# A change to a kernel

A Trainium2 kernel in Tile. Each change is traced through the code before it is run; then its result is given, and at the end why.

## The inputs

From the reference program:

~~~python
kernel_name = 'mk_flamingo_gated_d2_seqx_r2_d0c4ad'
~~~

The reference program's inputs, by name, type and shape:

~~~text
x: float32 [4, 1024, 1024]
ctx_2048: float32 [4, 1024, 1024]
g_xattn: float32 [2]
g_ffn: float32 [2]
L0_ffn_weight: float32 [1024, 1024]
L0_ffn_norm_weight: float32 [1024]
L1_ffn_router_w: float32 [1024, 8]
L1_ffn_Wa: float32 [8, 1024, 128]
L1_ffn_Wb: float32 [8, 128, 1024]
~~~

## The kernel

This version passes the check below. Parts that the changes do not touch are left out, as marked.

~~~python
import math
from contextlib import ExitStack
import concourse.bass as bass
import concourse.tile as tile
from concourse import bass_isa, mybir
from concourse.masks import make_identity, make_upper_triangular
from concourse._compat import with_exitstack
F32 = mybir.dt.float32
BF16 = mybir.dt.bfloat16
I32 = mybir.dt.int32
U32 = mybir.dt.uint32
AF = mybir.ActivationFunctionType
ALU = mybir.AluOpType
AX = mybir.AxisListType
RED = bass_isa.ReduceOp
PSUM = bass.MemoryType.PSUM
DRAM = bass.MemoryType.DRAM
P = 128
D = 1024
NB = D // P
HALF = 512
NE = 8
TOP_K = 2
NC = NE * NE
ORDERED = {
    mybir.EngineType.PE, mybir.EngineType.DVE, mybir.EngineType.Activation, mybir.EngineType.Pool,
}
W_COL, K_COL, B_COL, XW = D, D + 2, D + 3, D + 4
LN_EPS = 1e-5
# ... lines 30 to 44 stand in the diff
    tc: tile.TileContext,
    x: bass.AP,
    media: bass.AP,
# ... lines 48 to 54 stand in the diff
    wb: bass.AP,
    out: bass.AP,
):
    nc = tc.nc
    B, S, _ = x.shape
    NT = B * S // P
    TPB = S // P
    xr = x.rearrange("b (t p) d -> (b t) p d", p=P)
    mr = media.rearrange("b (t p) d -> (b t) p d", p=P)
    vr = values.rearrange("(t p) d -> t p d", p=P)
    const = ctx.enter_context(tc.tile_pool(name="const", bufs=1))
    small = ctx.enter_context(tc.tile_pool(name="small", bufs=4))
    dram = ctx.enter_context(tc.tile_pool(name="dram", bufs=1, space=DRAM))
    ident = const.tile([P, P], F32, name="ident")
    make_identity(nc, ident)
    ident16 = const.tile([P, P], BF16, name="ident16")
    make_identity(nc, ident16)
    neg_half = const.tile([P, 1], F32, name="neg_half")
    nc.gpsimd.memset(neg_half, -0.5)
    half_c = const.tile([P, 1], F32, name="half_c")
    nc.gpsimd.memset(half_c, 0.5)
    neg_magic = const.tile([P, 1], F32, name="neg_magic")
    nc.gpsimd.memset(neg_magic, -MAGIC)
    gates = const.tile([P, 4], F32, name="gates")
    nc.sync.dma_start(gates[:, 0:2], g_xattn.partition_broadcast(P))
    nc.sync.dma_start(gates[:, 2:4], g_ffn.partition_broadcast(P))
    tg = const.tile([P, 4], F32, name="tg")
    nc.scalar.activation(tg, gates, AF.Tanh)
    tg_x0, tg_x1, tg_f0, tg_f1 = (tg[:, i : i + 1] for i in range(4))
    gamma_sb = const.tile([P, D], F32, name="gamma_sb")
    nc.sync.dma_start(gamma_sb, gamma.partition_broadcast(P))
    mean_all = const.tile([P, NT], F32, name="mean_all")
    a_all = const.tile([P, NT], F32, name="a_all")
    amax_all = const.tile([P, NT], F32, name="amax_all")
    w0T = const.tile([P, NB, D], BF16, name="w0T")
    w_scale = const.tile([P, 1], F32, name="w_scale")
    NTOK = NT * P
# ... lines 92 to 94 left out
    list_dram = dram.tile([NROW + 1, P], I32, name="lists")
    x1_dram = [dram.tile([P, D], F32, name=f"x1_{t}", tag=f"x1_{t}") for t in range(NT)]
    def power(dst, src, exponent):
        nc.gpsimd.tensor_tensor(dst, src, exponent, ALU.pow)
    def mean_var(src, name):
        st = small.tile([P, 2, 6], F32, tag="st", name=f"st_{name}")
        for j in range(2):
            nc.vector.bn_stats(st[:, j, :], src[:, j * HALF : (j + 1) * HALF])
        mv = small.tile([P, 2], F32, tag="mv", name=f"mv_{name}")
        nc.vector.bn_aggr(mv, st.rearrange("p a b -> p (a b)"))
        return mv
    def rsqrt_var(mv, name):
        ve = small.tile([P, 1], F32, tag="ve", name=f"ve_{name}")
        nc.vector.tensor_scalar(ve, mv[:, 1:2], LN_EPS, None, ALU.add)
        rstd = small.tile([P, 1], F32, tag="rstd", name=f"rstd_{name}")
        power(rstd, ve, neg_half)
        return rstd
    def normalize(dst, src, mv, rstd, name, scale=1.0):
        if scale != 1.0:
            k = small.tile([P, 1], F32, tag="lnk", name=f"lnk_{name}")
            nc.vector.tensor_scalar(k, rstd, scale, None, ALU.mult)
        else:
            k = rstd
# ... lines 118 to 239 stand in the diff
            nc.gpsimd.partition_all_reduce(tot_all, tot, P, RED.add)
            nc.vector.tensor_scalar(
                w_scale, tot_all, 1.0 / (D * D), SCALE_EPS, ALU.mult, ALU.max
            )
            nc.vector.reciprocal(w_inv, w_scale)
        def ternary_block(j):
# ... lines 246 to 279 stand in the diff
    nc.gpsimd.partition_all_reduce(a_scale, rowmax, P, RED.max)
    nc.vector.tensor_scalar(a_scale, a_scale, SCALE_EPS, None, ALU.max)
    to_q = const.tile([P, 1], F32, name="to_q")
    nc.vector.reciprocal(to_q, a_scale)
    nc.vector.tensor_scalar(to_q, to_q, QP, None, ALU.mult)
    aq_all = const.tile([P, NT], F32, name="aq_all")
    nc.vector.tensor_scalar(aq_all, a_all, to_q, None, ALU.mult)
    f0_scale = const.tile([P, 1], F32, name="f0_scale")
    nc.vector.tensor_scalar(f0_scale, a_scale, 1.0 / QP, w_scale, ALU.mult, ALU.mult)
    nc.vector.tensor_tensor(f0_scale, f0_scale, tg_f0, ALU.mult)
    before = const.tile([P, P], BF16, name="before")
    make_upper_triangular(nc, before, 1.0, diag=False)
    ones16 = const.tile([P, P], BF16, name="ones16")
    nc.gpsimd.memset(ones16, 1.0)
    class_i = const.tile([P, NC], I32, name="class_i")
    nc.gpsimd.iota(class_i, pattern=[[1, NC]], base=0, channel_multiplier=0)
    class_f = const.tile([P, NC], F32, name="class_f")
    nc.vector.tensor_copy(class_f, class_i)
    token = const.tile([P, NT], I32, name="token")
    nc.gpsimd.iota(token, pattern=[[P, NT]], base=0, channel_multiplier=1)
    seen = const.tile([P, NC], BF16, name="seen")
    nc.gpsimd.memset(seen, 0.0)
    wts = ctx.enter_context(tc.tile_pool(name="wts", bufs=1))
# ... lines 303 to 305 left out
    w2 = s2.enter_context(tc.tile_pool(name="w2", bufs=2))
    ps_s = s2.enter_context(tc.tile_pool(name="ps_s", bufs=2, space=PSUM))
    ps_t = s2.enter_context(tc.tile_pool(name="ps_t2", bufs=1, space=PSUM))
    ps_v = s2.enter_context(tc.tile_pool(name="ps_v", bufs=2, space=PSUM))
    ps_a = s2.enter_context(tc.tile_pool(name="ps_a", bufs=1, space=PSUM))
    nowhere = w2.tile([P, NROW], I32, tag="sq", name="nowhere")
# ... lines 312 to 320 left out
    def load_rows(t):
        xs[t] = w2.tile([P, XW], F32, tag="x", name=f"y_{t}", bufs=6)
        nc.sync.dma_start(xs[t][:, 0:D], x1_dram[t])
    def load_keys(t):
        kvs[t] = w2.tile([P, D], F32, tag="kv", name=f"kv_{t}")
        nc.sync.dma_start(kvs[t], mr[t])
    def load_values(t):
        vTs[t] = w2.tile([P, NB, P], F32, tag="vT", name=f"vT_{t}")
        nc.sync.dma_start(vTs[t].rearrange("p k j -> p (k j)"), vr[t])
# ... lines 330 to 333 left out
    def halves(hf):
        return slice(hf * HALF, (hf + 1) * HALF)
    class BitLinear:
        def __init__(self, t):
            self.t, self.x = t, xs[t][:, 0:D]
        def scale(self):
            t = self.t
            self.u = w2.tile([P, D], F32, tag="u", name=f"u2_{t}", bufs=1)
            nc.vector.scalar_tensor_tensor(
                self.u, self.x, mean_all[:, t : t + 1], gamma_sb, ALU.subtract, ALU.mult
# ... lines 344 to 349 left out
        def quantize(self):
            nc.vector.tensor_scalar(self.u, self.u, QN, MAGIC, ALU.max, ALU.add)
            self.q = w2.tile([P, D], BF16, tag="q16", name=f"q16_{self.t}", bufs=1)
            nc.scalar.activation(self.q, self.u, AF.Identity, bias=neg_magic)
        def transpose(self):
            self.pt = ps_t.tile([P, NB, P], BF16, tag="pt", name=f"ptq_{self.t}")
            for k in range(NB):
                nc.tensor.transpose(self.pt[:, k, :], self.q[:, k * P : (k + 1) * P], ident16)
            self.qT = w2.tile([P, NB, P], BF16, tag="qT16", name=f"qT16_{self.t}", bufs=1)
            nc.scalar.copy(self.qT, self.pt)
        def product(self, hf):
            cols = halves(hf)
            po = ps_a.tile([P, HALF], F32, tag="acc", name=f"f0_{self.t}_{hf}")
            for k in range(NB):
                nc.tensor.matmul(
                    po, self.qT[:, k, :], w0T[:, k, cols],
                    start=(k == 0), stop=(k == NB - 1),
                )
            self.po = po
        def add(self, hf):
            cols = halves(hf)
            nc.vector.scalar_tensor_tensor(
                self.x[:, cols], self.po, f0_scale, self.x[:, cols], ALU.mult, ALU.add
            )
        def moments(self):
            self.mv = mean_var(self.x, f"c{self.t}")
            self.rstd = rsqrt_var(self.mv, f"c{self.t}")
        def offset(self):
            t = self.t
            self.k = small.tile([P, 1], F32, tag="lnk", name=f"lnk_c{t}")
            nc.vector.tensor_scalar(self.k, self.rstd, 1.0 / math.sqrt(P), None, ALU.mult)
            self.nb = small.tile([P, 1], F32, tag="lnb", name=f"lnb_c{t}")
            nc.vector.tensor_scalar(self.nb, self.mv[:, 0:1], self.k, -1.0, ALU.mult, ALU.mult)
        def queries(self):
            t = self.t
            qs[t] = w2.tile([P, D], F32, tag="q", name=f"q_{t}")
            nc.scalar.activation(qs[t], self.x, AF.Identity, bias=self.nb, scale=self.k)
    class Softmax:
        def __init__(self, t, mb):
            self.t, self.mb, self.name = t, mb, f"{t}_{mb}"
        def scores(self):
            t, mb, kv = self.t, self.mb, kvs[self.t]
            sc = ps_s.tile([P, D], F32, tag="sc", name=f"sc_{self.name}")
# ... lines 393 to 398 left out
            nc.vector.tensor_reduce(nmax, sc, AX.X, ALU.max, negate=True)
            self.rden = small.tile([P, 1], F32, tag="rden", name=f"rden_{self.name}")
            self.e = w2.tile([P, D], F32, tag="e", name=f"e_{self.name}", bufs=3)
            self.den = small.tile([P, 1], F32, tag="den", name=f"den_{self.name}")
            nc.scalar.activation(self.e, sc, AF.Exp, bias=nmax, accum_out=self.den)
        def total(self):
            nc.vector.reciprocal(self.rden, self.den)
        def weights(self):
            nc.scalar.activation(self.e, self.e, AF.Copy, scale=self.rden)
        def turn(self):
            t, hf, j = self.t, self.mb // 4, self.mb % 4
            if j == 0:
                sqs[t] = w2.tile([P, 4, NB, 4, 32], F32, tag="sq", name=f"sq_{t}_{hf}")
# ... lines 412 to 415 left out
            if j == 3:
                eT = w2.tile([P, 4, NB, P], F32, tag="eT", name=f"eT_{t}_{hf}")
# ... lines 418 to 425 left out
                eTs[t, hf] = eT
    sqs, eTs, avs = {}, {}, {}
    def attend(t, hf, piece):
        if piece == 0:
            avs[t] = ps_v.tile([P, HALF], F32, tag="av", name=f"av_{t}_{hf}")
        eT, po = eTs[t, hf], avs[t]
# ... lines 432 to 438 left out
    def attended(t, hf):
        cols, x = halves(hf), xs[t]
        nc.vector.scalar_tensor_tensor(
            x[:, cols], avs[t], tg_x1, x[:, cols], ALU.mult, ALU.add
        )
    class Route:
        def __init__(self, t):
            self.t, self.x = t, xs[t]
        def moments(self):
            t = self.t
            self.mv = mean_var(self.x, f"d{t}")
            ve = small.tile([P, 1], F32, tag="ve", name=f"ve_d{t}")
            nc.vector.tensor_scalar(ve, self.mv[:, 1:2], LN_EPS, None, ALU.add)
            self.rstd = self.x[:, K_COL : K_COL + 1]
            power(self.rstd, ve, neg_half)
            self.nrm = small.tile([P, 1], F32, tag="nrm", name=f"nrm_{t}")
            nc.gpsimd.tensor_scalar(
                self.nrm, self.mv[:, 1:2], self.rstd, self.rstd, ALU.mult, ALU.mult
            )
            power(self.nrm, self.nrm, half_c)
            nc.gpsimd.tensor_scalar(
                self.nrm, self.nrm, math.sqrt(D), NORM_EPS, ALU.mult, ALU.max
            )
        def normalize(self):
            t = self.t
            nb = self.x[:, B_COL : B_COL + 1]
            nc.vector.tensor_scalar(nb, self.mv[:, 0:1], self.rstd, -1.0, ALU.mult, ALU.mult)
            self.h = w2.tile([P, D], F32, tag="h", name=f"hm_{t}", bufs=1)
            nc.scalar.activation(
                self.h, self.x[:, 0:D], AF.Identity, bias=nb, scale=self.rstd
            )
        def transpose(self, g):
            if g == 0:
                self.hT = w2.tile([P, NB, P], F32, tag="mT", name=f"hmT_{self.t}", bufs=1)
            self.pt = ps_t.tile([P, 4, P], F32, tag="pt", name=f"pt_hmT_{self.t}_{g}")
            for j in range(4):
                k = 4 * g + j
                nc.tensor.transpose(
                    self.pt[:, j, :], self.h[:, k * P : (k + 1) * P], ident
                )
        def take(self, g):
            nc.scalar.copy(self.hT[:, 4 * g : 4 * g + 4, :], self.pt)
        def logits(self):
            self.pr = ps_a.tile([P, NE], F32, tag="acc", name=f"pr_{self.t}")
            for k in range(NB):
                nc.tensor.matmul(
                    self.pr, self.hT[:, k, :], wr_sb[:, k, :],
                    start=(k == 0), stop=(k == NB - 1),
                )
        def softmax(self):
            t = self.t
            nc.vector.reciprocal(self.nrm, self.nrm)
# ... lines 491 to 493 left out
            nc.vector.tensor_reduce(lmax, lg, AX.X, ALU.max, negate=True)
            self.pe = small.tile([P, NE], F32, tag="pe", name=f"pe_{t}")
            self.den = small.tile([P, 1], F32, tag="rsum", name=f"rsum_{t}")
            nc.scalar.activation(self.pe, lg, AF.Exp, bias=lmax, accum_out=self.den)
        def choose(self):
            t, pe, den = self.t, self.pe, self.den
            nc.vector.reciprocal(den, den)
# ... lines 501 to 508 left out
            nc.vector.tensor_tensor(wsum, top[:, 0:1], top[:, 1:2], ALU.add)
            nc.vector.reciprocal(wsum, wsum)
# ... lines 511 to 521 left out
            nc.gpsimd.tensor_tensor(self.x[:, W_COL : W_COL + 2], kept, moved, ALU.add)
# ... lines 523 to 526 left out
            nc.gpsimd.tensor_tensor(both, i0, i1, ALU.add)
            self.cls = small.tile([P, 1], F32, tag="cls", name=f"cls_{t}")
            nc.gpsimd.tensor_scalar(self.cls, low, NE - 1.0, both, ALU.mult, ALU.add)
# ... lines 530 to 532 left out
        def count(self):
            self.pk = ps_t.tile([P, NC], F32, tag="pt", name=f"pk_{self.t}")
            nc.tensor.matmul(self.pk, ones16, seen, start=True, stop=False)
            nc.tensor.matmul(self.pk, before, self.oh, start=False, stop=True)
        def enlist(self):
            t = self.t
            ahead = small.tile([P, NC], F32, tag="ahead", name=f"ahead_{t}")
            nc.vector.tensor_tensor(ahead, self.pk, self.oh, ALU.mult)
            nc.vector.tensor_tensor(seen, seen, self.oh, ALU.add)
            rank = small.tile([P, 1], F32, tag="rank", name=f"rank_{t}")
            nc.vector.tensor_reduce(rank, ahead, AX.X, ALU.add)
            self.slot = small.tile([P, 1], I32, tag="slot", name=f"slot_{t}")
            nc.vector.tensor_scalar(
                self.slot, self.cls, float(NTOK), rank, ALU.mult, ALU.add
# ... lines 547 to 555 left out
    def step(t, mb, before):
# ... lines 557 to 560 left out
        if route and mb == 3:
            route.transpose(0)
            route.take(0)
# ... lines 564 to 567 left out
        if now:
            now.total()
# ... lines 570 to 576 left out
        elif mb == 1:
            if lin:
                lin.product(1)
            if route:
                route.normalize()
            if listed:
                listed.enlist()
            if lin2:
                lin2.scale()
        elif mb == 2:
            if listed:
                listed.send()
            if lin:
                lin.add(1)
            if lin2:
                lin2.clip()
        elif mb == 3:
            if route:
                route.transpose(1)
                route.take(1)
            if lin:
                lin.moments()
        elif mb == 4:
            if done is not None:
                attended(done, 0)
            if lin2:
                lin2.quantize()
        elif mb == 5:
# ... lines 605 to 609 left out
        elif mb == 6:
            if route:
                route.choose()
        elif mb == 7:
            if route:
                route.classify()
            if lin2:
                lin2.add(0)
        if done is not None:
# ... lines 619 to 623 left out
        elif mb == 5 and lin2:
            lin2.transpose()
        elif mb == 6 and lin2:
            lin2.product(0)
        if mb == 0 and 0 <= t < NT:
            load_values(t)
        if mb == 2 and t + 3 < NT:
            load_rows(t + 3)
            lins[t + 3] = BitLinear(t + 3)
        if mb == 3 and 0 <= t + 1 < NT:
# ... lines 634 to 636 left out
        elif mb == 4 and 0 < t <= NE:
# ... lines 638 to 642 left out
    with tc.manual_schedule(engines=ORDERED):
        for t in range(-2, NT + 3):
            for mb in range(NB):
                now = step(t, mb, now)
# ... lines 647 to 649 left out
    plan = ctx.enter_context(tc.tile_pool(name="plan", bufs=1))
    wb_sb = plan.tile([P, NE, D], F32, name="wb_sb")
    for e in range(NE):
        nc.sync.dma_start(wb_sb[:, e, :], wb[e])
    idx = plan.tile([P, NC], I32, name="idx")
    experts = [plan.tile([1, NC], I32, name=f"experts_{i}") for i in range(TOP_K)]
    with ExitStack() as s3:
        p3 = s3.enter_context(tc.tile_pool(name="p3", bufs=1))
        ps_p = s3.enter_context(tc.tile_pool(name="ps_p", bufs=1, space=PSUM))
# ... lines 659 to 662 left out
        row_i = column("row_i", dtype=I32)
        nc.gpsimd.iota(row_i, pattern=[[1, 1]], base=0, channel_multiplier=1)
        lo_i, hi_i = column("lo_i", dtype=I32), column("hi_i", dtype=I32)
        nc.vector.tensor_scalar(lo_i, row_i, 3, None, ALU.arith_shift_right)
        nc.vector.tensor_scalar(hi_i, row_i, NE - 1, None, ALU.bitwise_and)
# ... lines 668 to 676 left out
        nc.vector.tensor_scalar(
            groups, count, 1.0 / P, (P - 1) / (2.0 * P), ALU.mult, ALU.add
        )
        nc.vector.tensor_scalar(groups, groups, MAGIC, MAGIC, ALU.add, ALU.subtract)
# ... lines 681 to 687 left out
        nc.vector.tensor_tensor(starts, ends, groups, ALU.subtract)
        nc.vector.tensor_scalar(vals[:, 0:1], row_f, float(LIST), starts, ALU.mult, ALU.subtract)
# ... lines 690 to 701 left out
        nc.vector.tensor_scalar(rest, row_f, float(NROW), None, ALU.subtract)
# ... lines 703 to 705 left out
        nc.vector.scalar_tensor_tensor(rows_f, got[:, 3:4], rest, base, ALU.mult, ALU.add)
        rows = column("rows", dtype=I32)
        nc.vector.tensor_scalar(rows, rows_f, float(NROW), None, ALU.add)
        lists = column("lists_i", P, I32)
        nc.gpsimd.indirect_dma_start(
            lists, None, list_dram[:, :], bass.IndirectOffsetOnAxis(ap=rows[:, :1], axis=0)
# ... lines 712 to 715 left out
        nc.tensor.transpose(pl, lists_f, ident[0:NC, 0:NC])
        nc.vector.tensor_copy(idx, pl)
    w3 = ctx.enter_context(tc.tile_pool(name="w3", bufs=2))
    ps_d = ctx.enter_context(tc.tile_pool(name="ps_d", bufs=1, space=PSUM))
    ps_t3 = ctx.enter_context(tc.tile_pool(name="ps_t3", bufs=2, space=PSUM))
    ps_u = ctx.enter_context(tc.tile_pool(name="ps_u", bufs=2, space=PSUM))
    out_rows = out.rearrange("b s d -> (b s) d")
    class Group:
        def __init__(self, s):
            self.s = s
        def gather(self):
            s = self.s
            self.x = w3.tile([P, XW], F32, tag="xg", name=f"xg_{s}", bufs=5)
            nc.gpsimd.indirect_dma_start(
                self.x, None, x3_dram[:, :],
                bass.IndirectOffsetOnAxis(ap=idx[:, s : s + 1], axis=0),
            )
        def normalize(self):
            self.h = w3.tile([P, D], F32, tag="hg", name=f"hg_{self.s}")
            nc.scalar.activation(
                self.h, self.x[:, 0:D], AF.Identity,
                bias=self.x[:, B_COL : B_COL + 1], scale=self.x[:, K_COL : K_COL + 1],
            )
        def transpose(self):
            s = self.s
            self.hT = w3.tile([P, NB, P], F32, tag="hgT", name=f"hgT_{s}")
            for g in range(2):
                pt = ps_t3.tile([P, 4, P], F32, tag="pt", name=f"pt_hg_{s}_{g}")
                for j in range(4):
                    k = 4 * g + j
                    nc.tensor.transpose(pt[:, j, :], self.h[:, k * P : (k + 1) * P], ident)
                nc.scalar.copy(self.hT[:, 4 * g : 4 * g + 4, :], pt)
        def choose(self):
# ... lines 749 to 751 left out
            for i in range(TOP_K):
                e = nc.vector.value_load(experts[i][0:1, s : s + 1], min_val=0, max_val=NE - 1)
                nc.vector.tensor_copy(
                    self.wa[:, :, i, :],
                    wa_sb[:, bass.ds(e, 1), :, :].rearrange("p o k r -> p (o k) r"),
                )
                self.e.append(e)
        def fetch(self):
            self.wb = w3.tile([P, TOP_K, D], F32, tag="wbg", name=f"wbg_{self.s}")
            for i, e in enumerate(self.e):
                nc.vector.tensor_copy(
                    self.wb[:, i, :], wb_sb[:, bass.ds(e, 1), :].rearrange("p o d -> p (o d)")
                )
        def down(self):
            s = self.s
            po = ps_d.tile([P, TOP_K, P], F32, tag="dn", name=f"dn_{s}")
            for k in range(NB):
                nc.tensor.matmul(
                    po, self.hT[:, k, :], self.wa[:, k, :, :],
# ... lines 771 to 778 left out
        def turn(self):
            s = self.s
            pt = ps_d.tile([P, TOP_K, P], F32, tag="yt", name=f"yt_{s}")
            for i in range(TOP_K):
                nc.tensor.transpose(pt[:, i, :], self.y[:, i, :], ident)
            self.yT = w3.tile([P, TOP_K, P], F32, tag="ygT", name=f"ygT_{s}")
            nc.scalar.copy(self.yT, pt)
        def up(self):
            s = self.s
            po = ps_u.tile([P, D], F32, tag="up", name=f"up_{s}")
            for hf in range(2):
                for i in range(TOP_K):
                    nc.tensor.matmul(
                        po[:, halves(hf)], self.yT[:, i, :], self.wb[:, i, halves(hf)],
                        start=(i == 0), stop=(i == TOP_K - 1),
                    )
            o = w3.tile([P, D], F32, tag="og", name=f"og_{s}", bufs=3)
            nc.vector.scalar_tensor_tensor(o, po, tg_f1, self.x[:, 0:D], ALU.mult, ALU.add)
            nc.gpsimd.indirect_dma_start(
                out_rows,
                bass.IndirectOffsetOnAxis(ap=idx[:, s : s + 1], axis=0),
# ... lines 800 to 802 left out
                oob_is_err=False,
            )
    gs = [Group(s) for s in range(NG)]
    with tc.manual_schedule(engines=ORDERED):
        for g in gs[0:4]:
            g.gather()
        for g in gs[0:2]:
            g.normalize()
            g.transpose()
            g.choose()
        gs[0].down()
        gs[0].fetch()
        for s, g in enumerate(gs):
            g.turn()
            if s + 4 < NG:
                gs[s + 4].gather()
            if s + 1 < NG:
                gs[s + 1].down()
            if s + 2 < NG:
                gs[s + 2].normalize()
                gs[s + 2].transpose()
                gs[s + 2].choose()
            if s + 1 < NG:
# ... lines 826 to 832 stand in the diff
def kernel(**inputs):
    import numpy as _np
    import concourse.bacc as _bacc
    import concourse.tile as _tile
    from concourse import mybir as _mybir
# ... lines 838 to 843 stand in the diff
    for name in _INS:
        a = _np.ascontiguousarray(inputs[name])
        arrays[f"in_{name}_dram"] = a
        args.append(
            nc.dram_tensor(
                f"in_{name}_dram", a.shape, _mybir.dt.from_np(a.dtype), kind="ExternalInput"
            ).ap()
        )
    for i, (shape, dtype) in enumerate(_OUTS):
        dt = _mybir.dt.from_np(_np.dtype(dtype))
        args.append(nc.dram_tensor(f"out_{i}_dram", shape, dt, kind="ExternalOutput").ap())
    with _tile.TileContext(nc) as tc:
        flamingo_kernel(tc, *args)
    r = _run(nc, [arrays], core_ids=[0])
    return r.results[0]["out_0_dram"]
~~~

## The check

Each version is built for the chip and then run in the instruction-level simulator with its race detector on. The run must end, and the outputs must be finite and agree with the reference within bounds. A version can fail by a data race, a semaphore race, a deadlock, NaN or inf, wrong values, a read of memory that it has not written, or a refusal by the build. The simulator fills memory that was never written with NaN and refuses most reads of bytes that still belong to an earlier tile. Tile gives a tile its slot at its first write; tiles of one tag take their slots in the order in which the code first writes them, while other ready work may be reordered; a deadlock over slots is found when the kernel is built.

## Change 1, to the kernel above

~~~diff
--- before.py
+++ after.py
@@ -30,15 +30,14 @@
 FP8_MAX = 448.0
 ACT_EPS = 1e-4
 W_EPS = 1e-6
-FP8_MIN_NORMAL = 2.0**-6
 RMS_EPS = 1e-6
 SCALE_EPS = 1e-5
 QP = 127.0
 QN = -128.0
 NORM_EPS = 1e-12
 MAGIC = 1.5 * 2.0**23
-FP8_MAGIC = 1.5 * 2.0**20
-EXPONENT_BITS = 0x7F800000
+FP8_LIFT = 2.0**20
+FP8_FLOOR = 1.5 * 2.0**14
 @with_exitstack
 def flamingo_kernel(
     ctx: ExitStack,
@@ -48,7 +47,7 @@
     values: bass.AP,
     g_xattn: bass.AP,
     g_ffn: bass.AP,
-    w_ffn0: bass.AP,
+    w_t: bass.AP,
     gamma: bass.AP,
     w_router: bass.AP,
     wa: bass.AP,
@@ -118,122 +117,194 @@
         nb = small.tile([P, 1], F32, tag="lnb", name=f"lnb_{name}")
         nc.vector.tensor_scalar(nb, mv[:, 0:1], k, -1.0, ALU.mult, ALU.mult)
         nc.scalar.activation(dst, src, AF.Identity, bias=nb, scale=k)
-    def blocks(t):
-        return t.rearrange("p (b k) -> p b k", k=P)
-    def over_blocks(cols, n=NB):
-        return cols.unsqueeze(2).to_broadcast([P, n, P])
-    def fp8_scales(amax, eps, name):
-        safe = small.tile([P, NB], F32, tag="safe", name=f"safe_{name}")
-        nc.vector.tensor_scalar(safe, amax, eps, None, ALU.max)
-        up = small.tile([P, NB], F32, tag="up", name=f"up_{name}")
-        nc.vector.reciprocal(up, safe)
-        nc.vector.tensor_scalar(up, up, FP8_MAX, None, ALU.mult)
-        down = small.tile([P, NB], F32, tag="down", name=f"down_{name}")
-        nc.vector.tensor_scalar(down, safe, 1.0 / FP8_MAX, None, ALU.mult)
-        return up, down
-    def fp8_round(pool, dst, y, up, name, sub_engine):
-        for k in range(NB):
-            blk = y[:, k * P : (k + 1) * P]
-            nc.scalar.activation(blk, blk, AF.Copy, scale=up[:, k : k + 1])
-        pm = pool.tile([P, D], F32, tag="pm", name=f"pm_{name}")
-        nc.vector.tensor_scalar(
-            pm.bitcast(I32), y.bitcast(I32), EXPONENT_BITS, None, ALU.bitwise_and
-        )
-        nc.vector.tensor_scalar(pm, pm, FP8_MIN_NORMAL, FP8_MAGIC, ALU.max, ALU.mult)
-        nc.vector.tensor_tensor(y, y, pm, ALU.add)
-        sub_engine.tensor_tensor(dst, y, pm, ALU.subtract)
+    def cols(k):
+        return slice(k * P, (k + 1) * P)
     with ExitStack() as s1:
         w1 = s1.enter_context(tc.tile_pool(name="w1", bufs=2))
         wqp = s1.enter_context(tc.tile_pool(name="wqp", bufs=4))
-        w0p = s1.enter_context(tc.tile_pool(name="w0p", bufs=1))
-        ps_b = s1.enter_context(tc.tile_pool(name="ps_b", bufs=2, space=PSUM))
         ps_t = s1.enter_context(tc.tile_pool(name="ps_t", bufs=2, space=PSUM))
-        ps_m = s1.enter_context(tc.tile_pool(name="ps_m", bufs=2, space=PSUM))
+        ps_m = s1.enter_context(tc.tile_pool(name="ps_m", bufs=3, space=PSUM))
+        gamma_abs = w1.tile([P, D], F32, name="gamma_abs", bufs=1)
+        nc.scalar.activation(gamma_abs, gamma_sb, AF.Abs)
         wqs = {}
         NH = HALF // P
-        def media_quantize(t):
-            c = w1.tile([P, D], F32, tag="c", name=f"c_{t}", bufs=3)
-            nc.sync.dma_start(c, mr[t])
-            rmax = small.tile([P, NB], F32, tag="rmax", name=f"rmax_{t}")
-            nc.vector.tensor_reduce(rmax, blocks(c), AX.X, ALU.max, apply_absolute_value=True)
-            bmax = small.tile([P, NB], F32, tag="bmax", name=f"bmax_{t}")
-            nc.gpsimd.partition_all_reduce(bmax, rmax, P, RED.max)
-            up, down = fp8_scales(bmax, W_EPS, f"w{t}")
-            q = w1.tile([P, D], BF16, tag="cq", name=f"cq_{t}", bufs=3)
-            fp8_round(w1, q, c, up, f"w{t}", nc.vector)
-            return q, down
-        def media_transpose(t, q, down):
-            b, hf, j = t // TPB, t % TPB // NH, t % NH
-            if j == 0:
-                wqs[b, hf] = wqp.tile([P, NB, HALF], F32, tag="wq", name=f"wq_{b}_{hf}")
-            pt = ps_b.tile([P, NB, P], BF16, tag="ptb", name=f"ptc_{t}")
-            for k in range(NB):
-                nc.tensor.transpose(pt[:, k, :], q[:, k * P : (k + 1) * P], ident16)
-            nc.vector.tensor_tensor(
-                wqs[b, hf][:, :, j * P : (j + 1) * P], pt, over_blocks(down), ALU.mult
-            )
-        def quantize(t):
-            xt = w1.tile([P, D], F32, tag="x", name=f"x_{t}", bufs=4)
-            nc.sync.dma_start(xt, xr[t])
-            mv = mean_var(xt, f"a{t}")
-            rstd = rsqrt_var(mv, f"a{t}")
-            h = w1.tile([P, D], F32, tag="h", name=f"h_{t}", bufs=3)
-            normalize(h, xt, mv, rstd, f"a{t}")
-            amax = small.tile([P, NB], F32, tag="rmax", name=f"amax_{t}")
-            nc.vector.tensor_reduce(amax, blocks(h), AX.X, ALU.max, apply_absolute_value=True)
-            up, down = fp8_scales(amax, ACT_EPS, f"x{t}")
-            fp8_round(w1, h, h, up, f"x{t}", nc.gpsimd)
-            nc.gpsimd.tensor_tensor(blocks(h), blocks(h), over_blocks(down), ALU.mult)
-            return xt, h
-        def transpose_rows(t, h):
-            hT = w1.tile([P, NB, P], F32, tag="hT", name=f"hT_{t}")
-            for g in range(2):
-                pt = ps_t.tile([P, 4, P], F32, tag="pt", name=f"ptx_{t}_{g}")
-                for j in range(4):
-                    k = 4 * g + j
-                    nc.tensor.transpose(pt[:, j, :], h[:, k * P : (k + 1) * P], ident)
-                nc.scalar.copy(hT[:, 4 * g : 4 * g + 4, :], pt)
-            return hT
-        def product(t, hT):
-            pm = ps_m.tile([P, D], F32, tag="mm", name=f"mm_{t}")
-            for hf in range(2):
-                wq = wqs[t // TPB, hf]
+        SPLIT = 5
+        def junk():
+            return w1.tile([P, D], F32, tag="junk", name="junk", bufs=1)
+        def total(src, name, mean=None, func=AF.Copy):
+            tot = small.tile([P, 1], F32, tag=f"tot{func == AF.Copy}", name=f"tot_{name}")
+            if mean is None:
+                nc.scalar.activation(junk(), src, func, accum_out=tot)
+            else:
+                nc.scalar.activation(junk(), src, func, bias=mean, scale=-1.0, accum_out=tot)
+            return tot
+        class Fp8:
+            def scales(self, amax, eps):
+                name = self.name
+                self.down = small.tile([P, NB], F32, tag=f"down{name[0]}", name=f"down_{name}")
+                nc.vector.tensor_scalar(
+                    self.down, amax, eps, 1.0 / FP8_MAX, ALU.max, ALU.mult
+                )
+                self.up = small.tile([P, NB], F32, tag=f"up{name[0]}", name=f"up_{name}")
+                nc.vector.reciprocal(self.up, self.down)
+                self.lift = small.tile([P, NB], F32, tag=f"lift{name[0]}", name=f"lift_{name}")
+                nc.vector.tensor_scalar(self.lift, self.up, FP8_LIFT, None, ALU.mult)
+            def round(self, src, size):
+                name = self.name
+                k16 = w1.tile([P, D], BF16, tag="k16", name=f"k16_{name}")
+                for k in range(NB):
+                    nc.vector.tensor_scalar(
+                        k16[:, cols(k)], size[:, cols(k)], self.lift[:, k : k + 1],
+                        FP8_FLOOR, ALU.mult, ALU.max,
+                    )
+                y = w1.tile([P, D], F32, tag="y", name=f"y8_{name}")
+                for k in range(NB):
+                    nc.vector.scalar_tensor_tensor(
+                        y[:, cols(k)], src[:, cols(k)], self.up[:, k : k + 1],
+                        k16[:, cols(k)], ALU.mult, ALU.add,
+                    )
+                self.q = w1.tile([P, D], BF16, tag=f"q{name[0]}", name=f"q8_{name}")
+                nc.vector.tensor_tensor(self.q, y, k16, ALU.subtract)
+            def dequantize(self, dst, blocks):
+                for k in blocks:
+                    nc.scalar.activation(
+                        dst[:, k, :], self.q[:, cols(k)], AF.Copy,
+                        scale=self.down[:, k : k + 1],
+                    )
+        class Media(Fp8):
+            def __init__(self, t):
+                self.t, self.name = t, f"w{t}"
+            def load(self):
+                self.c = w1.tile([P, D], F32, tag="c", name=f"c_{self.t}", bufs=3)
+                nc.sync.dma_start(self.c, vr[self.t])
+            def range(self):
+                rmax = small.tile([P, NB], F32, tag="rmaxw", name=f"rmax_{self.name}")
+                nc.vector.tensor_reduce(
+                    rmax, self.c.rearrange("p (b k) -> p b k", k=P), AX.X, ALU.max,
+                    apply_absolute_value=True,
+                )
+                self.amax = small.tile([P, NB], F32, tag="bmax", name=f"bmax_{self.name}")
+                nc.gpsimd.partition_all_reduce(self.amax, rmax, P, RED.max)
+            def magnitude(self):
+                self.size = w1.tile([P, D], BF16, tag="sizew", name=f"size_{self.name}")
+                nc.scalar.activation(self.size, self.c, AF.Abs)
+            def quantize(self):
+                self.scales(self.amax, W_EPS)
+                self.round(self.c, self.size)
+                b, hf, j = self.t // TPB, self.t % TPB // NH, self.t % NH
+                if j == 0:
+                    wqs[b, hf] = wqp.tile([P, NB, HALF], F32, tag="wq", name=f"wq_{b}_{hf}")
+                self.dst = wqs[b, hf][:, :, cols(j)]
+                for k in range(SPLIT, NB):
+                    nc.vector.tensor_scalar(
+                        self.dst[:, k, :], self.q[:, cols(k)], self.down[:, k : k + 1], None,
+                        ALU.mult,
+                    )
+            def store(self):
+                self.dequantize(self.dst, range(SPLIT))
+        class Rows(Fp8):
+            def __init__(self, t):
+                self.t, self.name = t, f"x{t}"
+            def load(self):
+                self.x = w1.tile([P, D], F32, tag="x", name=f"x_{self.t}", bufs=6)
+                nc.sync.dma_start(self.x, xr[self.t])
+            def sum(self):
+                self.tot = total(self.x, f"a{self.t}")
+            def mean(self):
+                self.mu = small.tile([P, 1], F32, tag="mua", name=f"mu_a{self.t}")
+                nc.vector.tensor_scalar(self.mu, self.tot, 1.0 / D, None, ALU.mult)
+            def square(self):
+                self.tot2 = total(self.x, f"b{self.t}", self.mu, AF.Square)
+            def variance(self):
+                ve = small.tile([P, 1], F32, tag="vea", name=f"ve_a{self.t}")
+                nc.vector.tensor_scalar(ve, self.tot2, 1.0 / D, LN_EPS, ALU.mult, ALU.add)
+                self.rstd = small.tile([P, 1], F32, tag="rstda", name=f"rstd_a{self.t}")
+                power(self.rstd, ve, neg_half)
+            def normalize(self):
+                t = self.t
+                nb = small.tile([P, 1], F32, tag="nba", name=f"nb_a{t}")
+                nc.vector.tensor_scalar(nb, self.mu, self.rstd, -1.0, ALU.mult, ALU.mult)
+                self.h = w1.tile([P, D], F32, tag="h", name=f"h_{t}")
+                nc.scalar.activation(self.h, self.x, AF.Identity, bias=nb, scale=self.rstd)
+                self.size = w1.tile([P, D], BF16, tag="sizex", name=f"size_{self.name}")
+                nc.scalar.activation(self.size, self.x, AF.Abs, bias=nb, scale=self.rstd)
+            def range(self):
+                self.amax = small.tile([P, NB], F32, tag="amaxx", name=f"amax_{self.name}")
+                nc.vector.tensor_reduce(
+                    self.amax, self.h.rearrange("p (b k) -> p b k", k=P), AX.X, ALU.max,
+                    apply_absolute_value=True,
+                )
+            def quantize(self):
+                self.scales(self.amax, ACT_EPS)
+                self.round(self.h, self.size)
+            def restore(self):
+                self.hd = w1.tile([P, NB, P], F32, tag="hd", name=f"hd_{self.t}")
+                self.dequantize(self.hd, range(NB))
+            def transpose(self):
+                self.pt = []
+                for g in range(2):
+                    pt = ps_t.tile([P, 4, P], F32, tag="pt", name=f"ptx_{self.t}_{g}")
+                    for j in range(4):
+                        nc.tensor.transpose(pt[:, j, :], self.hd[:, 4 * g + j, :], ident)
+                    self.pt.append(pt)
+            def take(self):
+                self.hT = w1.tile([P, NB, P], F32, tag="hT", name=f"hT_{self.t}")
+                for g in range(2):
+                    nc.scalar.copy(self.hT[:, 4 * g : 4 * g + 4, :], self.pt[g])
+            def product(self, hf):
+                if hf == 0:
+                    self.pm = ps_m.tile([P, D], F32, tag="mm", name=f"mm_{self.t}")
+                wq = wqs[self.t // TPB, hf]
                 for k in range(NB):
                     nc.tensor.matmul(
-                        pm[:, hf * HALF : (hf + 1) * HALF], hT[:, k, :], wq[:, k, :],
+                        self.pm[:, hf * HALF : (hf + 1) * HALF], self.hT[:, k, :], wq[:, k, :],
                         start=(k == 0), stop=(k == NB - 1),
                     )
-            return pm
-        def residual(t, pm, xt):
-            x1 = w1.tile([P, D], F32, tag="x1", name=f"x1s_{t}")
-            nc.vector.scalar_tensor_tensor(x1, pm, tg_x0, xt, ALU.mult, ALU.add)
-            nc.sync.dma_start(x1_dram[t], x1)
-            mv1 = mean_var(x1, f"b{t}")
-            nc.vector.tensor_copy(mean_all[:, t : t + 1], mv1[:, 0:1])
-            va = small.tile([P, 1], F32, tag="va", name=f"va_{t}")
-            nc.vector.tensor_scalar(
-                va, mv1[:, 1:2], 1.0 + RMS_EPS, RMS_EPS * LN_EPS, ALU.mult, ALU.add
-            )
-            power(a_all[:, t : t + 1], va, neg_half)
-            u = w1.tile([P, D], F32, tag="u", name=f"u_{t}", bufs=1)
-            nc.vector.scalar_tensor_tensor(
-                u, x1, mv1[:, 0:1], gamma_sb, ALU.subtract, ALU.mult
-            )
-            um = small.tile([P, 1], F32, tag="um", name=f"um_{t}")
-            nc.vector.tensor_reduce(um, u, AX.X, ALU.max, apply_absolute_value=True)
-            nc.vector.tensor_tensor(
-                amax_all[:, t : t + 1], um, a_all[:, t : t + 1], ALU.mult
-            )
+            def residual(self):
+                t = self.t
+                self.x1 = w1.tile([P, D], F32, tag="x1", name=f"x1s_{t}")
+                tot = small.tile([P, 1], F32, tag="totr", name=f"tot_r{t}")
+                nc.vector.scalar_tensor_tensor(
+                    self.x1, self.pm, tg_x0, self.x, ALU.mult, ALU.add, accum_out=tot
+                )
+                nc.sync.dma_start(x1_dram[t], self.x1)
+                self.mean1 = mean_all[:, t : t + 1]
+                nc.vector.tensor_scalar(self.mean1, tot, 1.0 / D, None, ALU.mult)
+            def spread(self):
+                self.tot3 = total(self.x1, f"c{self.t}", self.mean1, AF.Square)
+                self.far = w1.tile([P, D], F32, tag="far", name=f"far_{self.t}", bufs=1)
+                nc.scalar.activation(
+                    self.far, self.x1, AF.Abs, bias=self.mean1, scale=-1.0
+                )
+            def factor(self):
+                t = self.t
+                va = small.tile([P, 1], F32, tag="va", name=f"va_{t}")
+                nc.vector.tensor_scalar(
+                    va, self.tot3, (1.0 + RMS_EPS) / D, RMS_EPS * LN_EPS, ALU.mult, ALU.add
+                )
+                power(a_all[:, t : t + 1], va, neg_half)
+            def extreme(self):
+                t = self.t
+                um = small.tile([P, 1], F32, tag="um", name=f"um_{t}")
+                u = w1.tile([P, D], F32, tag="u", name=f"u_{t}", bufs=1)
+                nc.vector.tensor_tensor_reduce(
+                    u, self.far, gamma_abs, 1.0, 0.0, ALU.mult, ALU.max, um
+                )
+                nc.vector.tensor_tensor(
+                    amax_all[:, t : t + 1], um, a_all[:, t : t + 1], ALU.mult
+                )
         raw = []
+        part = small.tile([P, NB], F32, tag="wpart", name="wpart", bufs=1)
         w_inv = small.tile([P, 1], F32, tag="winv", name="w_inv", bufs=1)
+        def load_linear(hf):
+            w = wqp.tile([P, NH, D], F32, tag="wq", name=f"w0_{hf}")
+            nc.sync.dma_start(
+                w, w_t[hf * HALF : (hf + 1) * HALF, :].rearrange("(j p) o -> p j o", p=P)
+            )
+            raw.extend(w[:, j, :] for j in range(NH))
+        def ternary_sum(j):
+            nc.scalar.activation(junk(), raw[j], AF.Abs, accum_out=part[:, j : j + 1])
         def ternary_scale():
-            part = small.tile([P, NB], F32, tag="wpart", name="wpart", bufs=1)
-            for j in range(NB):
-                w = w0p.tile([P, D], F32, tag=f"w0_{j}", name=f"w0_{j}")
-                nc.sync.dma_start(w, w_ffn0[j * P : (j + 1) * P, :])
-                junk = w1.tile([P, D], F32, tag="pm", name=f"junk_{j}")
-                nc.scalar.activation(junk, w, AF.Abs, accum_out=part[:, j : j + 1])
-                raw.append(w)
             tot = small.tile([P, 1], F32, tag="wtot", name="wtot", bufs=1)
             nc.vector.tensor_reduce(tot, part, AX.X, ALU.add)
             tot_all = small.tile([P, 1], F32, tag="wtota", name="wtota", bufs=1)
@@ -246,34 +317,111 @@
             w = raw[j]
             nc.vector.tensor_scalar(w, w, w_inv, 1.0, ALU.mult, ALU.min)
             nc.vector.tensor_scalar(w, w, -1.0, MAGIC, ALU.max, ALU.add)
-            q = w1.tile([P, D], BF16, tag="cq", name=f"w0q_{j}", bufs=3)
-            nc.scalar.activation(q, w, AF.Identity, bias=neg_magic)
-            pt = ps_b.tile([P, NB, P], BF16, tag="ptb", name=f"ptw_{j}")
-            for k in range(NB):
-                nc.tensor.transpose(pt[:, k, :], q[:, k * P : (k + 1) * P], ident16)
-            nc.scalar.copy(w0T[:, :, j * P : (j + 1) * P], pt)
-        ready = {0: quantize(0)}
-        media_q = {}
-        for t in range(TPB):
-            media_transpose(t, *media_quantize(t))
-        ready[1] = quantize(1)
-        hTs = {0: transpose_rows(0, ready[0][1])}
-        for t in range(NT):
-            if t + 1 < NT:
-                hTs[t + 1] = transpose_rows(t + 1, ready[t + 1][1])
-            pm = product(t, hTs.pop(t))
-            if t + 2 < NT:
-                ready[t + 2] = quantize(t + 2)
-            tm = t + TPB
-            if tm < NT:
-                media_q[tm] = media_quantize(tm)
-            for k in [k for k in media_q if k < tm or k % TPB == TPB - 1]:
-                media_transpose(k, *media_q.pop(k))
-            residual(t, pm, ready.pop(t)[0])
-            if t == 0:
+            nc.scalar.activation(w0T[:, j, :], w, AF.Identity, bias=neg_magic)
+        rows = [Rows(t) for t in range(NT)]
+        media_t = [Media(t) for t in range(NT)]
+        def at(items, t):
+            return items[t] if 0 <= t < len(items) else None
+        def step(t):
+            near, new, ahead, past = (at(rows, t + i) for i in (1, 2, 3, -1))
+            m, mp, mn = (at(media_t, t + TPB + i) for i in (0, -1, 2))
+            rows[t].product(0)
+            if past:
+                past.residual()
+            if near:
+                near.restore()
+            if m:
+                m.range()
+            if mp and t:
+                mp.store()
+            if m:
+                m.magnitude()
+            if new:
+                new.range()
+            if ahead:
+                ahead.sum()
+            if past:
+                past.spread()
+            if new:
+                new.quantize()
+            if near:
+                near.transpose()
+                near.take()
+            rows[t].product(1)
+            if ahead:
+                ahead.mean()
+                ahead.square()
+            if past:
+                past.factor()
+            if m:
+                m.quantize()
+            if ahead:
+                ahead.variance()
+            if past:
+                past.extreme()
+            if ahead:
+                ahead.normalize()
+            if at(rows, t + 4):
+                rows[t + 4].load()
+            if mn:
+                mn.load()
+            last = t - (NT - TPB)
+            if last in (0, 1):
+                load_linear(last)
+            if 1 <= last < 5:
+                ternary_sum(2 * last - 2)
+                ternary_sum(2 * last - 1)
+            if last == 5:
                 ternary_scale()
-            elif t <= NB:
-                ternary_block(t - 1)
+            if 5 <= last:
+                for j in range(3 * (last - 5), min(3 * (last - 4), NB)):
+                    ternary_block(j)
+        def stats(r):
+            r.sum()
+            r.mean()
+            r.square()
+            r.variance()
+            r.normalize()
+        with tc.manual_schedule(engines=ORDERED):
+            rows[0].load()
+            media_t[0].load()
+            media_t[1].load()
+            rows[1].load()
+            media_t[2].load()
+            stats(rows[0])
+            media_t[0].range()
+            media_t[0].magnitude()
+            media_t[1].range()
+            media_t[0].quantize()
+            rows[0].range()
+            media_t[0].store()
+            rows[0].quantize()
+            rows[0].restore()
+            rows[0].transpose()
+            rows[0].take()
+            for t in range(1, TPB):
+                if t + 1 < TPB:
+                    media_t[t + 1].range()
+                media_t[t].magnitude()
+                media_t[t].quantize()
+                media_t[t].store()
+                if t + 2 < TPB + 2:
+                    media_t[t + 2].load()
+                if t == 2:
+                    stats(rows[1])
+                elif t == 3:
+                    rows[2].load()
+                    rows[3].load()
+                elif t == 5:
+                    rows[1].range()
+                    rows[1].quantize()
+                    stats(rows[2])
+            for t in range(NT):
+                step(t)
+            rows[NT - 1].residual()
+            rows[NT - 1].spread()
+            rows[NT - 1].factor()
+            rows[NT - 1].extreme()
     rowmax = small.tile([P, 1], F32, tag="rowmax", name="rowmax", bufs=1)
     nc.vector.tensor_reduce(rowmax, amax_all, AX.X, ALU.max)
     a_scale = const.tile([P, 1], F32, name="a_scale")
@@ -826,7 +974,7 @@
                 gs[s + 1].fetch()
             g.up()
 _INS = [
-    "x", "ctx_2048", "ctx_2048_t", "g_xattn", "g_ffn", "L0_ffn_weight", "L0_ffn_norm_weight",
+    "x", "ctx_2048", "ctx_2048_t", "g_xattn", "g_ffn", "L0_ffn_weight_t", "L0_ffn_norm_weight",
     "L1_ffn_router_w", "L1_ffn_Wa", "L1_ffn_Wb",
 ]
 _OUTS = [((4, 1024, 1024), "float32")]
@@ -838,6 +986,7 @@
     from concourse.bass_utils import run_bass_kernel_spmd as _run
     inputs = dict(inputs)
     m = _np.asarray(inputs["ctx_2048"]).reshape(-1, P, NB, P)
+    inputs["L0_ffn_weight_t"] = _np.asarray(inputs["L0_ffn_weight"]).T
     inputs["ctx_2048_t"] = m.transpose(0, 3, 2, 1).reshape(-1, D)
     nc = _bacc.Bacc("TRN2", target_bir_lowering=False, num_devices=1)
     arrays, args = {}, []
~~~

### Trace

1. The diff, hunk by hunk.
 - Constants: `FP8_MIN_NORMAL`, `FP8_MAGIC` and `EXPONENT_BITS` go; `FP8_LIFT = 2**20` and `FP8_FLOOR = 1.5 * 2**14` come.
 - Signature: `w_ffn0` becomes `w_t`, in the same position.
 - Stage 1: closures become `Media` and `Rows`, issued under `manual_schedule`. Pool `w0p` and PSUM pool `ps_b` go and `ps_m` gets 3 buffers. New tags are junk, k16, y, qw/qx, sizew/sizex, hd, far and many small ones. Media now comes from `vr`.
 - Linear weight: two `wq`-tagged tiles; `ternary_block` writes `w0T[:, j, :]`.
 - Host: `L0_ffn_weight_t` is the transpose.

2. Sizes: B=4, S=1024, so NT=32, TPB=8, NB=8, NH=4. PSUM: `ps_t` takes 2 × 1 bank; `ps_m` takes 3 × [P, 1024] fp32 = 6 banks. That is exactly 8, and the stage-2 PSUM pools open after `s1`. Each half of `pm` is its own bank, so the two `start` groups do not clear each other's bits.

3. SBUF, w1 in KiB: gamma_abs 4, junk 4, k16 4, y 8, qw 4, qx 4, c 12, sizew 4, x 24, h 8, sizex 4, hd 8, hT 8, x1 8, far 4, u 4 = 112. `wqp` is 4 × 16 = 64, so 176 together (180224 bytes). The printed const tiles come to about 23328 bytes: w0T 16384, gamma 4096, ident 512, ident16 256, before 256, ones16 256, classes 512, token and seen 256, four [P, NT] 512, nine tiny ones 288. That leaves about 212,800 − 203,552, about 9,250 bytes, for `small`. Its printed stage-1 tags with four buffers are 18 × 4 × 32 = 2304 bytes; the five single-buffer tags add 160. The stage-2 tags, about 28 at 128 bytes plus `ahead` 1024 and `oh` about 512, add roughly 5200. The estimate fits by about 1.6 KiB. Some `small` tags stand in left-out lines, so the exact total cannot be formed.

4. Does the media layout still match? The host writes tile rows as (feature, block, token), so `c[feature, k*128+token]`. `range` reduces over tokens, then `partition_all_reduce` over features: the same 128×128 block maximum as before. `dst[:, k, :]` receives features on partitions and tokens on columns, as the old transpose produced. This matches.

5. Is the new rounding right? For |y| in [2^e, 2^(e+1)), k16 = |y|·2^20 has fp32 ulp 2^(e-3), the same as 1.5·2^20·2^e. Two bf16 roundings may move k16 across a binade only when |y| is within about 1/128 of a power of two. There both grids round y to that power, because the half step is at least 1/32 relative. A negative y with k16 = 2^(e+20) falls into the finer binade, again only near the power. The floor 1.5·2^14 gives step 2^-9, the old 2^-6 minimum case. Ties keep parity, since a bf16 k16 is a multiple of 2^16 ulps. The subtraction yields at most 4 significant bits, exact in bf16. The values agree.

6. Who writes `wq` before each product? The prologue quantizes and stores media 0 to 7. Step 0 quantizes media 8 and skips `mp.store` through `if mp and t`. In step 8, `rows[8].product(0)` reads wqs[1,0] (media 8 to 11, stored by step 4). Media 15 is stored in step 8 by `mp.store()`, traced before `rows[t].product(1)` reads wqs[1,1]. At t=24 media 31 is stored the same way. DVE writes k=5..7 and ACT k=0..4, so every column is covered.

7. `wq` slots: (2,0) is first written at the end of step 8, after rows 7 finished with (0,0) in step 7. (2,1) comes in step 12, (3,0) in step 16, (3,1) in step 20. `load_linear(0)` at t=24 needs (2,0), last read by rows 23; `load_linear(1)` at t=25 takes (2,1). Each slot is free in trace order.

8. Could the fixed engine order deadlock on other tags? x (6): step t loads t+4 into the slot of t-2, whose residual was in step t-1. c (3): step t loads media t+10 after media t+7 was quantized. h and sizex (2): rows t+3 are normalized after rows t+2 quantized. qw (2): quantized in step t, stored in t+1. qx (2) and downx (4) live one step. hd, hT (2): `take` of t+1 follows product(1) of t-1. pt (2): both tiles are read by `take` before the next transposes. pm (3): live to the next step. x1 (2) and far (1) are consumed within their step, apart from the x1 DMA. junk has only ACT writers and no reader. No tag's next first write precedes the last use it needs.

9. Prologue: rows 1 stats at t=2, quantize at t=5, then rows 2 stats. Step 0 restores row 1, ranges row 2, and sums row 3, which was loaded at t=3. Media 3 to 9 are loaded as t runs 1 to 7, and step 0 loads 10. After the loop, rows 31 get residual, spread, factor and extreme; rows 30 got theirs in step 31. So all of `amax_all`, `a_all` and `mean_all` are written.

10. Statistics: Square of (mean − x) summed and divided by D is the population variance. `scalar_tensor_tensor` has op1 add and an `accum_out`, `tot`, which `mean1` takes as a sum. It has one PSUM tensor, `self.pm`, which the rule of at most one PSUM input permits. `mean1` is written by DVE before ACT takes it as bias, a tracked tile dependency.

11. `tensor_tensor_reduce(u, far, gamma_abs, 1.0, 0.0, mult, max, um)`: both inputs are full 128-partition SBUF tiles, the initial value 0 is safe under max of nonnegatives, and |x−m|·|γ| equals the old absolute value. The positional signature is not printed, and the Trainium skill does not say; the intent is consistent.

12. Linear weight: `raw[j]` holds input rows j·128.. by output columns, so `w0T[:, j, :]` is exactly what `w0T[:, k, cols]` expects. Sums run for j=0..7 at last=1..4, and j=4 is first read at last=3, after the load at last=1. Scale comes at last=5; blocks 0-2, 3-5, 6-7 follow at last=5,6,7, all inside t≤31.

13. Python names: methods called `range` are class attributes, so `range(NB)` inside methods still means the builtin. `rows` and `step` are rebound only after stage 1. `name="junk"` repeats; nothing printed forbids it.

14. Weighing: no race, missing write or slot cycle was found. The riskiest new access is product(1) at each batch change reading the last media tile, closed by `mp.store()` before `rows[t].product(1)`. What remains is a build refusal over space or the new reduce call. The forecast is a pass.

Verdict before the run: it passes the check (chance of passing: 78 in 100).

### Result

The version passed the check.

## Why change 1 passed

A near version was refused by the build:

~~~text
ValueError: Not enough space for pool "wqp" with 64 kb per partition, max_allocated=0 in MemoryType.SB. There was 61.65625 kb per partition left
  Pool allocated at kernel.py:124
  line 1006, in kernel: flamingo_kernel(tc, *args)
~~~

From that version to this one:

~~~diff
--- before.py
+++ after.py
@@ -207,5 +207,5 @@
                 self.t, self.name = t, f"x{t}"
             def load(self):
-                self.x = w1.tile([P, D], F32, tag="x", name=f"x_{self.t}", bufs=7)
+                self.x = w1.tile([P, D], F32, tag="x", name=f"x_{self.t}", bufs=6)
                 nc.sync.dma_start(self.x, xr[self.t])
             def sum(self):
@@ -362,6 +362,6 @@
             if ahead:
                 ahead.normalize()
-            if at(rows, t + 5):
-                rows[t + 5].load()
+            if at(rows, t + 4):
+                rows[t + 4].load()
             if mn:
                 mn.load()
@@ -414,5 +414,4 @@
                     rows[3].load()
                 elif t == 5:
-                    rows[4].load()
                     rows[1].range()
                     rows[1].quantize()
~~~

The tightest point is SBUF in stage 1. The x tag holds 4 KiB tiles: `self.x = w1.tile([P, D], F32, tag="x", name=f"x_{self.t}", bufs=6)`. Together with the other `w1` tags it makes 112 KiB, and `wqp` then needs 4 × 16 = 64 KiB.

The near version had `bufs=7` there. Its build found 61.65625 KiB left for `wqp`, 2.34375 KiB short. One x buffer fewer gives back 4 KiB, so this version has 65.65625 KiB at that point and 1.65625 KiB to spare. That the 64 KiB must fit in what is left is the message's rule.

Six buffers suffice, and the loads also come one row later: `rows[t + 4].load()` reuses the slot of row t-2, whose last reader, `past.residual()`, ran in step t-1. At the end of step t, the six slots hold rows t-1 to t+4; row t-1 has had its last read traced earlier in that step, so five rows, t to t+4, are still needed.

The other risk, media tiles reaching `wqs` late, is closed by `mp.store()`, which stands before `rows[t].product(1)`. Media 15 is quantized in step 7 and stored in step 8, before that product reads wqs[1, 1]. PSUM is exactly full at 2 + 6 = 8 banks.

The trace in hindsight. The forecast was right. Step 3 decided it, with step 8 for the slots. Recounted, step 3 leaves about 9,250 − 2304 − 160 − 5200, about 1,600 bytes or 1.6 KiB; the near version's message implies 1.65625 KiB, or 1696 bytes.

Step 3 guessed the stage-2 `small` tags from left-out lines, and the result confirms that the total fits. Step 11 took the argument order of `tensor_tensor_reduce` on intent; the pass settles for the builder and simulator that the call is accepted and its values agree. A run on a chip is not run.

To carry over. When a rewrite adds pool tags and deeper prefetch, add the bytes of all SBUF pools open at the same time against the per-partition limit, and check that the buffer count of each prefetched tag is at least the number of rows live at once, each from its load to its last read.
